# A change to a kernel

A Trainium2 kernel in raw Bass. Each change is traced through the code before it is run; then its result is given, and at the end why.

## The reference

~~~python
import numpy as np
import jax
import jax.numpy as jnp
def _softmax(x, axis=-1):
    return jax.nn.softmax(x, axis=axis)
def _gelu(x):
    return jax.nn.gelu(x, approximate=True)
def _silu(x):
    return jax.nn.silu(x)
def _sigmoid(x):
    return jax.nn.sigmoid(x)
def _layernorm(x, axis=-1, eps=1e-05):
    m = jnp.mean(x, axis=axis, keepdims=True)
    v = jnp.var(x, axis=axis, keepdims=True)
    return (x - m) / jnp.sqrt(v + eps)
def _scatter_add(tgt, idx, src, axis=0):
    return tgt.at[idx].add(src)
def _segment_sum(src, seg, n):
    return jax.ops.segment_sum(src, seg, n)
kernel_name = 'mk_rec_standalone_d1_rec_r8_607844'
def setup_inputs(seed: int=0):
    np.random.seed(seed)
    _w = jnp.asarray
    def _rec_inputs():
        import jax
        import jax.numpy as jnp
        _rk = jax.random.key(seed)
        r_feature_emb = -0.000292821 + 1.00034 * jax.random.normal(jax.random.fold_in(_rk, 1), (2048, 32, 64), jnp.float32)
        return r_feature_emb
    r_feature_emb = _rec_inputs()
    def _L0_rec_setup():
        import jax, jax.numpy as jnp
        import numpy as np
        NUM_FIELDS = 32
        EMBED_DIM = 64
        INTERACT_DIM = NUM_FIELDS * (NUM_FIELDS - 1) // 2
        key = jax.random.key(seed)
        k1, k2 = jax.random.split(key)
        feature_emb = jax.random.normal(k1, (256, NUM_FIELDS, EMBED_DIM), dtype=jnp.float32)
        std = float(np.sqrt(2.0 / (EMBED_DIM + EMBED_DIM)))
        bilinear_W = jax.random.normal(k2, (INTERACT_DIM, EMBED_DIM, EMBED_DIM), dtype=jnp.float32) * std
        return {'feature_emb': feature_emb, 'bilinear_W': bilinear_W}
    _L0_rec_all = _L0_rec_setup()
    _L0_rec_in = {k: v for k, v in _L0_rec_all.items() if k in ('bilinear_W',)}
    del _L0_rec_all
    return {'r_feature_emb': r_feature_emb, 'L0_rec_bilinear_W': _L0_rec_in['bilinear_W']}
def reference(r_feature_emb, L0_rec_bilinear_W):
    import jax
    import jax.numpy as jnp
    def _L0_rec_ref(feature_emb, bilinear_W):
        import jax, jax.numpy as jnp
        import numpy as np
        NUM_FIELDS = 32
        EMBED_DIM = 64
        INTERACT_DIM = NUM_FIELDS * (NUM_FIELDS - 1) // 2
        nf = feature_emb.shape[1]
        i_idx, j_idx = jnp.triu_indices(nf, k=1)
        v_i = feature_emb[:, i_idx, :]
        v_j = feature_emb[:, j_idx, :]
        proj = jnp.einsum('bpd,pde->bpe', v_i, bilinear_W)
        return proj * v_j
    y = _L0_rec_ref(r_feature_emb, L0_rec_bilinear_W)
    return y
_drawn_inputs = setup_inputs
def setup_inputs(seed=0):
    import zlib
    import numpy as np
    out = dict(_drawn_inputs(seed))
    spreads = {}
    factors = {}
    for name, (base, spread) in spreads.items():
        noise = np.random.default_rng([zlib.crc32(name.encode()), seed]).standard_normal(out[name].shape)
        drawn = base * np.exp(spread * noise) if base else spread * noise
        out[name] = jnp.asarray(drawn.astype(out[name].dtype))
    for name, factor in factors.items():
        out[name] = (out[name] * factor).astype(out[name].dtype)
    return out
~~~

## The kernel

This version passes the check below.

~~~python
import numpy as np
import concourse.bass as bass
from concourse import mybir
from contextlib import ExitStack
def bilinear_interaction_kernel(
    nc: bass.Bass,
    x: bass.AP,
    w_common: bass.AP,
    w_next: bass.AP,
    out: bass.AP,
):
    fp32 = mybir.dt.float32
    fp32r = mybir.dt.float32r
    ALU = mybir.AluOpType
    B, F, D = x.shape
    PAIRS = F * (F - 1) // 2
    ROWS = 128
    TILES = B // ROWS
    DUOS = F // 2
    BANK = 512
    PER_BANK = BANK // D
    SLOT_BANKS = 2
    SLOTS = 3
    TURN_BANKS = 2
    XT_DUOS = 4
    AHEAD = 2
    SPLITS = 2
    RAWS = 2
    STAGES = 5
    CHUNK_PAIRS = F - 1
    def pairs_of(field):
        return F - 1 - field
    def first_pair(field):
        return sum(pairs_of(f) for f in range(field))
    def fields_of(k):
        return [f for f in (2 * k, 2 * k + 1) if pairs_of(f)]
    SINGLE = 14
    units = []
    for field in range(F - 1):
        n = pairs_of(field)
        cut = n if n <= SINGLE else (n + 1) // 2
        units.append((field, 0, cut))
        if cut < n:
            units.append((field, cut, n - cut))
    UNITS = len(units)
    assert UNITS % SLOTS == 0 and max(n for _, _, n in units) <= SLOT_BANKS * PER_BANK
    chunks = []
    for field in range(F - 1):
        if chunks and sum(pairs_of(f) for f in chunks[-1]) + pairs_of(field) <= CHUNK_PAIRS:
            chunks[-1].append(field)
        else:
            chunks.append([field])
    CHUNKS = len(chunks)
    chunk_of = {f: c for c, fields in enumerate(chunks) for f in fields}
    chunk_units = [sum(chunk_of[f] <= c for f, _, _ in units) for c in range(CHUNKS)]
    ROUNDS = CHUNKS // STAGES
    assert CHUNKS % STAGES == 0 and DUOS % XT_DUOS == 0 and DUOS % SPLITS == 0
    x_v = x.rearrange("(t b) f d -> t b (f d)", b=ROWS)
    out_v = out.rearrange("(t b) p d -> t b (p d)", b=ROWS)
    with ExitStack() as ctx:
        def sb(name, shape, dt=fp32):
            return ctx.enter_context(nc.sbuf_tensor(name, shape, dt))
        def sem(name):
            return ctx.enter_context(nc.semaphore(name))
        w_sb = sb("w_sb", [2 * D, PAIRS * D], fp32r)
        w_raw = [sb(f"w_raw{r}", [2 * D, (F - 1) * D]) for r in range(RAWS)]
        x_sb = [sb(f"x_sb{s}", [ROWS, F * D]) for s in range(2)]
        x_hi = [sb(f"x_hi{g}", [ROWS, 2, 2, D], fp32r) for g in range(SPLITS)]
        x_lo = [sb(f"x_lo{g}", [ROWS, 2, 2, D]) for g in range(SPLITS)]
        xT = [sb(f"xT{q}", [2 * D, 2 * 2 * ROWS], fp32r) for q in range(XT_DUOS)]
        stage = [sb(f"stage{s}", [ROWS, CHUNK_PAIRS * D]) for s in range(STAGES)]
        ident = sb("ident", [ROWS, ROWS])
        slot = [ctx.enter_context(nc.psum_tensor(f"slot{s}", [ROWS, SLOT_BANKS * BANK], fp32))
                for s in range(SLOTS)]
        turn_bank = [ctx.enter_context(nc.psum_tensor(f"turn_bank{s}", [ROWS, BANK], fp32))
                     for s in range(TURN_BANKS)]
        ident_zero = sem("ident_zero")
        ident_ready = sem("ident_ready")
        raw_loaded = [sem(f"raw_loaded{r}") for r in range(RAWS)]
        w_hi_ready = sem("w_hi_ready")
        w_ready = sem("w_ready")
        x_loaded = [sem(f"x_loaded{s}") for s in range(2)]
        x_hi_ready = sem("x_hi_ready")
        x_lo_ready = sem("x_lo_ready")
        turned = sem("turned")
        xT_ready = sem("xT_ready")
        products_ready = sem("products_ready")
        units_done = sem("units_done")
        stored = [sem(f"stored{s}") for s in range(STAGES)]
        block = ctx.enter_context(nc.Block())
        def over_tiles(eng, tile):
            tile(0, 1, 0)
            with eng.Fori(0, TILES // 2 - 1) as i:
                tile(2 * i + 1, i + 1, 1)
                tile(2 * i + 2, i + 2, 0)
            tile(TILES - 1, TILES // 2, 1)
        def duo_twice(s, k):
            fields = x_sb[s][:, 2 * k * D:2 * (k + 1) * D].rearrange("b (f d) -> b f d", d=D)
            return fields.unsqueeze(2).to_broadcast([ROWS, 2, 2, D])
        def wrapped(t, loads, s, k):
            if k < DUOS:
                return t, loads, s, k
            return None if is_last(t) else (t + 1, loads + s, 1 - s, k - DUOS)
        def is_first(t):
            return isinstance(t, int) and t == 0
        def is_last(t):
            return isinstance(t, int) and t == TILES - 1
        def loads_of_raw(k):
            return sum(16 * len(fields_of(m)) for m in range(k % RAWS, k + 1, RAWS))
        @block.sync
        def _(sp):
            def load_x(t, s):
                sp.dma_start(x_sb[s][:, :], x_v[t, :, :]).then_inc(x_loaded[s], 16)
            def load_w(k):
                if k >= RAWS:
                    sp.wait_ge(w_ready, k - RAWS + 1)
                n = pairs_of(2 * k)
                raw = w_raw[k % RAWS]
                if n > 1:
                    c = sum(pairs_of(2 * m + 1) for m in range(k))
                    sp.dma_start(raw[:, D:n * D],
                                 w_common[:, c:c + n - 1, :].rearrange("r n d -> r (n d)")
                                 ).then_inc(raw_loaded[k % RAWS], 16)
                sp.dma_start(raw[0:D, 0:D], w_next[:, k, :]).then_inc(raw_loaded[k % RAWS], 16)
            load_x(0, 0)
            load_w(0)
            load_w(1)
            load_x(1, 1)
            load_w(2)
            load_w(3)
            def tile(t, loads, s):
                if not is_first(t) and not is_last(t):
                    sp.wait_ge(units_done, UNITS * t)
                    load_x(t + 1, 1 - s)
                w_next_duo = 2 * RAWS
                for c, fields in enumerate(chunks):
                    sp.wait_ge(units_done, UNITS * t + chunk_units[c])
                    a, n = first_pair(fields[0]) * D, sum(pairs_of(f) for f in fields) * D
                    sp.dma_start(out_v[t, :, a:a + n], stage[c % STAGES][:, 0:n]).then_inc(stored[c % STAGES], 16)
                    while is_first(t) and w_next_duo < DUOS and 2 * (w_next_duo - 2 * RAWS) + 1 <= fields[-1]:
                        load_w(w_next_duo)
                        w_next_duo += 1
            over_tiles(sp, tile)
            for s in range(STAGES):
                sp.wait_ge(stored[s], 16 * ROUNDS * TILES)
        @block.gpsimd
        def _(pool):
            nc.gpsimd.memset(ident[:, :], 0.0).then_inc(ident_zero, 1)
            pool.wait_ge(ident_zero, 1)
            nc.gpsimd.affine_select(out=ident[:, :], in_=ident[:, :], compare_op=ALU.not_equal, fill=1.0,
                                    base=0, pattern=[[-1, ROWS]], channel_multiplier=1).then_inc(ident_ready, 1)
            def tile(t, loads, s):
                for k in range(DUOS):
                    pool.wait_ge(x_hi_ready, DUOS * t + k + 1)
                    nc.gpsimd.tensor_tensor(x_lo[k % SPLITS][:, :, :, :], duo_twice(s, k),
                                            x_hi[k % SPLITS][:, :, :, :].bitcast(fp32),
                                            ALU.subtract).then_inc(x_lo_ready, 1)
            over_tiles(pool, tile)
        @block.scalar
        def _(act):
            def split_x(t, loads, s, k):
                if k == 0:
                    act.wait_ge(x_loaded[s], 16 * loads)
                if not is_first(t) or k >= SPLITS:
                    act.wait_ge(turned, DUOS * t + k - SPLITS + 1)
                nc.scalar.copy(x_hi[k % SPLITS][:, :, :, :], duo_twice(s, k)).then_inc(x_hi_ready, 1)
            def copy_turn(t, k):
                act.wait_ge(turned, DUOS * t + k + 1)
                n = 2 * ROWS * len(fields_of(k))
                nc.scalar.copy(xT[k % XT_DUOS][:, 0:n], turn_bank[k % TURN_BANKS][:, 0:n]).then_inc(xT_ready, 1)
            def split_w(k):
                act.wait_ge(raw_loaded[k % RAWS], loads_of_raw(k))
                for field in fields_of(k):
                    r = D * (field % 2)
                    a, n = first_pair(field) * D, pairs_of(field) * D
                    done = nc.scalar.copy(w_sb[r:r + D, a:a + n], w_raw[k % RAWS][r:r + D, r:r + n])
                done.then_inc(w_hi_ready, 1)
            def step(t, loads, s, k):
                if at := wrapped(t, loads, s, k):
                    copy_turn(at[0], at[3])
                if at := wrapped(t, loads, s, k + SPLITS):
                    split_x(*at)
            for k in range(SPLITS):
                split_x(0, 1, 0, k)
            for k in range(AHEAD):
                split_w(k)
                step(0, 1, 0, k)
            def tile(t, loads, s):
                for k in range(DUOS):
                    if is_first(t) and k + AHEAD < DUOS:
                        split_w(k + AHEAD)
                    step(t, loads, s, k + AHEAD)
            over_tiles(act, tile)
        @block.tensor
        def _(pe):
            pe.wait_ge(ident_ready, 1)
            def turn(t, k):
                pe.wait_ge(x_lo_ready, DUOS * t + k + 1)
                if not is_first(t) or k >= TURN_BANKS:
                    pe.wait_ge(xT_ready, DUOS * t + k - TURN_BANKS + 1)
                for m in range(len(fields_of(k))):
                    x_parts = x_lo[k % SPLITS][:, m, :, :], x_hi[k % SPLITS][:, m, :, :].bitcast(fp32)
                    for h, part in enumerate(x_parts):
                        c = (2 * m + h) * ROWS
                        done = nc.tensor.transpose(turn_bank[k % TURN_BANKS][:, c:c + ROWS],
                                                   part.rearrange("b r d -> b (r d)"), ident[:, :])
                done.then_inc(turned, 1)
            def products(t, number, field, first, n):
                if not is_first(t) or number >= SLOTS:
                    pe.wait_ge(units_done, UNITS * t + number - SLOTS + 1)
                k = field // 2
                for h in range(2):
                    c = (2 * (field % 2) + h) * ROWS
                    for lo in range(0, n, PER_BANK):
                        hi = min(n, lo + PER_BANK)
                        a = first_pair(field) + first
                        done = nc.tensor.matmul(slot[number % SLOTS][:, lo * D:hi * D],
                                                xT[k % XT_DUOS][:, c:c + ROWS],
                                                w_sb[:, (a + lo) * D:(a + hi) * D],
                                                start=(h == 0), stop=(h == 1))
                done.then_inc(products_ready, 1)
            for k in range(AHEAD):
                turn(0, k)
            def tile(t, loads, s):
                for k in range(DUOS):
                    if at := wrapped(t, loads, s, k + AHEAD):
                        turn(at[0], at[3])
                    pe.wait_ge(xT_ready, DUOS * t + k + 1)
                    if is_first(t):
                        pe.wait_ge(w_ready, k + 1)
                    for number, (field, first, n) in enumerate(units):
                        if field // 2 == k:
                            products(t, number, field, first, n)
            over_tiles(pe, tile)
        @block.vector
        def _(dve):
            def split_w(k):
                dve.wait_ge(w_hi_ready, k + 1)
                for field in fields_of(k):
                    r = D * (field % 2)
                    a, n = first_pair(field) * D, pairs_of(field) * D
                    done = nc.vector.tensor_tensor(w_sb[D - r:2 * D - r, a:a + n], w_raw[k % RAWS][r:r + D, r:r + n],
                                                   w_sb[r:r + D, a:a + n].bitcast(fp32), ALU.subtract)
                done.then_inc(w_ready, 1)
            for k in range(AHEAD):
                split_w(k)
            def tile(t, loads, s):
                dve.wait_ge(x_loaded[s], 16 * loads)
                for number, (field, first, n) in enumerate(units):
                    c = chunk_of[field]
                    if field == chunks[c][0] and first == 0 and (not is_first(t) or c >= STAGES):
                        dve.wait_ge(stored[c % STAGES], 16 * (ROUNDS * t + c // STAGES))
                    dve.wait_ge(products_ready, UNITS * t + number + 1)
                    a = first_pair(field) + first - first_pair(chunks[c][0])
                    j = field + 1 + first
                    nc.vector.tensor_tensor(stage[c % STAGES][:, a * D:(a + n) * D],
                                            slot[number % SLOTS][:, 0:n * D],
                                            x_sb[s][:, j * D:(j + n) * D], ALU.mult).then_inc(units_done, 1)
                    if is_first(t) and field % 2 and first + n == pairs_of(field) and field // 2 + AHEAD < DUOS:
                        split_w(field // 2 + AHEAD)
            over_tiles(dve, tile)
def kernel(r_feature_emb, L0_rec_bilinear_W):
    import concourse.bacc as _bacc
    from concourse import mybir as _mybir
    from concourse.bass_utils import run_bass_kernel_spmd as _run
    x = np.ascontiguousarray(r_feature_emb)
    w = np.asarray(L0_rec_bilinear_W)
    F = x.shape[1]
    number = {}
    for i in range(F):
        for j in range(i + 1, F):
            number[i, j] = len(number)
    even = [number[2 * k, j] for k in range(F // 2) for j in range(2 * k + 2, F)]
    odd = [number[2 * k + 1, j] for k in range(F // 2) for j in range(2 * k + 2, F)]
    nxt = [number[2 * k, 2 * k + 1] for k in range(F // 2)]
    w_common = np.ascontiguousarray(np.concatenate([w[even].transpose(1, 0, 2), w[odd].transpose(1, 0, 2)], axis=0))
    w_next = np.ascontiguousarray(w[nxt].transpose(1, 0, 2))
    nc = _bacc.Bacc("TRN2", target_bir_lowering=False, num_devices=1)
    arrays, args = {}, []
    for name, a in (("x", x), ("w_common", w_common), ("w_next", w_next)):
        arrays[name] = a
        args.append(nc.dram_tensor(name, a.shape, _mybir.dt.from_np(a.dtype), kind="ExternalInput").ap())
    out = nc.dram_tensor("out", (x.shape[0], len(number), x.shape[2]), _mybir.dt.from_np(x.dtype),
                         kind="ExternalOutput").ap()
    bilinear_interaction_kernel(nc, *args, out)
    r = _run(nc, [arrays], core_ids=[0])
    return r.results[0]["out"]
~~~

## The check

Each version is built for the chip and then run in the instruction-level simulator with its race detector on. The run must end, and the outputs must be finite and agree with the reference within bounds. A version can fail by a data race, a semaphore race, a deadlock, NaN or inf, wrong values, a read of memory that it has not written, or a refusal by the build. The simulator fills memory that was never written with NaN and refuses most reads of bytes that still belong to an earlier tile.

## Change 1, to the kernel above

~~~diff
--- before.py
+++ after.py
@@ -44,6 +44,14 @@
             units.append((field, cut, n - cut))
     UNITS = len(units)
     assert UNITS % SLOTS == 0 and max(n for _, _, n in units) <= SLOT_BANKS * PER_BANK
+    HELP_EVERY = 8
+    helped = [number for number in range(UNITS) if number % HELP_EVERY == HELP_EVERY // 2]
+    HELPED = len(helped)
+    def own_before(number):
+        return number - helped_before(number)
+    def helped_before(number):
+        return sum(h < number for h in helped)
+    OWN = own_before(UNITS)
     chunks = []
     for field in range(F - 1):
         if chunks and sum(pairs_of(f) for f in chunks[-1]) + pairs_of(field) <= CHUNK_PAIRS:
@@ -78,14 +86,18 @@
         ident_ready = sem("ident_ready")
         raw_loaded = [sem(f"raw_loaded{r}") for r in range(RAWS)]
         w_hi_ready = sem("w_hi_ready")
-        w_ready = sem("w_ready")
+        even_w_ready = sem("even_w_ready")
+        odd_rest_ready = sem("odd_rest_ready")
+        odd_w_ready = sem("odd_w_ready")
         x_loaded = [sem(f"x_loaded{s}") for s in range(2)]
         x_hi_ready = sem("x_hi_ready")
         x_lo_ready = sem("x_lo_ready")
         turned = sem("turned")
         xT_ready = sem("xT_ready")
         products_ready = sem("products_ready")
-        units_done = sem("units_done")
+        own_done = sem("own_done")
+        helped_copied = sem("helped_copied")
+        helped_done = sem("helped_done")
         stored = [sem(f"stored{s}") for s in range(STAGES)]
         block = ctx.enter_context(nc.Block())
         def over_tiles(eng, tile):
@@ -97,6 +109,14 @@
         def duo_twice(s, k):
             fields = x_sb[s][:, 2 * k * D:2 * (k + 1) * D].rearrange("b (f d) -> b f d", d=D)
             return fields.unsqueeze(2).to_broadcast([ROWS, 2, 2, D])
+        def place_of(field, first, n):
+            c = chunk_of[field]
+            a = first_pair(field) + first - first_pair(chunks[c][0])
+            return stage[c % STAGES][:, a * D:(a + n) * D]
+        def wait_for_stage(eng, t, field):
+            c = chunk_of[field]
+            if not is_first(t) or c >= STAGES:
+                eng.wait_ge(stored[c % STAGES], 16 * (ROUNDS * t + c // STAGES))
         def wrapped(t, loads, s, k):
             if k < DUOS:
                 return t, loads, s, k
@@ -113,7 +133,8 @@
                 sp.dma_start(x_sb[s][:, :], x_v[t, :, :]).then_inc(x_loaded[s], 16)
             def load_w(k):
                 if k >= RAWS:
-                    sp.wait_ge(w_ready, k - RAWS + 1)
+                    sp.wait_ge(even_w_ready, k - RAWS + 1)
+                    sp.wait_ge(odd_w_ready, k - RAWS + 1)
                 n = pairs_of(2 * k)
                 raw = w_raw[k % RAWS]
                 if n > 1:
@@ -122,19 +143,24 @@
                                  w_common[:, c:c + n - 1, :].rearrange("r n d -> r (n d)")
                                  ).then_inc(raw_loaded[k % RAWS], 16)
                 sp.dma_start(raw[0:D, 0:D], w_next[:, k, :]).then_inc(raw_loaded[k % RAWS], 16)
+            load_w(0)
             load_x(0, 0)
-            load_w(0)
             load_w(1)
             load_x(1, 1)
             load_w(2)
             load_w(3)
             def tile(t, loads, s):
                 if not is_first(t) and not is_last(t):
-                    sp.wait_ge(units_done, UNITS * t)
                     load_x(t + 1, 1 - s)
                 w_next_duo = 2 * RAWS
                 for c, fields in enumerate(chunks):
-                    sp.wait_ge(units_done, UNITS * t + chunk_units[c])
+                    own = OWN * t + own_before(chunk_units[c])
+                    if helped_before(chunk_units[c]) > (helped_before(chunk_units[c - 1]) if c else 0):
+                        of_helped = HELPED * t + helped_before(chunk_units[c]) if is_first(t) or is_last(t) else sp.to_reg(HELPED * t + helped_before(chunk_units[c]))
+                        sp.wait_ge(own_done, own)
+                        sp.wait_ge(helped_done, of_helped)
+                    else:
+                        sp.wait_ge(own_done, own)
                     a, n = first_pair(fields[0]) * D, sum(pairs_of(f) for f in fields) * D
                     sp.dma_start(out_v[t, :, a:a + n], stage[c % STAGES][:, 0:n]).then_inc(stored[c % STAGES], 16)
                     while is_first(t) and w_next_duo < DUOS and 2 * (w_next_duo - 2 * RAWS) + 1 <= fields[-1]:
@@ -149,12 +175,37 @@
             pool.wait_ge(ident_zero, 1)
             nc.gpsimd.affine_select(out=ident[:, :], in_=ident[:, :], compare_op=ALU.not_equal, fill=1.0,
                                     base=0, pattern=[[-1, ROWS]], channel_multiplier=1).then_inc(ident_ready, 1)
+            def split_w(k):
+                if len(fields_of(k)) == 2:
+                    pool.wait_ge(w_hi_ready, k + 1)
+                    field = 2 * k + 1
+                    a, n = first_pair(field) * D, pairs_of(field) * D
+                    raw = w_raw[k % RAWS][D:2 * D, D:D + n]
+                    nc.gpsimd.tensor_tensor(raw, raw, w_sb[D:2 * D, a:a + n].bitcast(fp32),
+                                            ALU.subtract).then_inc(odd_rest_ready, 1)
+            def split_x(t, loads, s, k):
+                pool.wait_ge(x_hi_ready, DUOS * t + k + 1)
+                nc.gpsimd.tensor_tensor(x_lo[k % SPLITS][:, :, :, :], duo_twice(s, k),
+                                        x_hi[k % SPLITS][:, :, :, :].bitcast(fp32),
+                                        ALU.subtract).then_inc(x_lo_ready, 1)
+            def help_with(t, s, number, field, first, n):
+                pool.wait_ge(helped_copied, HELPED * t + helped_before(number) + 1)
+                at, j = place_of(field, first, n), field + 1 + first
+                nc.gpsimd.tensor_tensor(at, at, x_sb[s][:, j * D:(j + n) * D], ALU.mult).then_inc(helped_done, 1)
+            for k in range(SPLITS):
+                split_x(0, 1, 0, k)
+            for k in range(AHEAD):
+                split_w(k)
+                split_x(0, 1, 0, k + SPLITS)
             def tile(t, loads, s):
                 for k in range(DUOS):
-                    pool.wait_ge(x_hi_ready, DUOS * t + k + 1)
-                    nc.gpsimd.tensor_tensor(x_lo[k % SPLITS][:, :, :, :], duo_twice(s, k),
-                                            x_hi[k % SPLITS][:, :, :, :].bitcast(fp32),
-                                            ALU.subtract).then_inc(x_lo_ready, 1)
+                    if is_first(t) and k + AHEAD < DUOS:
+                        split_w(k + AHEAD)
+                    if at := wrapped(t, loads, s, k + AHEAD + SPLITS):
+                        split_x(*at)
+                    for number, (field, first, n) in enumerate(units):
+                        if field // 2 == k and number in helped:
+                            help_with(t, s, number, field, first, n)
             over_tiles(pool, tile)
         @block.scalar
         def _(act):
@@ -175,21 +226,38 @@
                     a, n = first_pair(field) * D, pairs_of(field) * D
                     done = nc.scalar.copy(w_sb[r:r + D, a:a + n], w_raw[k % RAWS][r:r + D, r:r + n])
                 done.then_inc(w_hi_ready, 1)
+            def finish_w(k):
+                if len(fields_of(k)) == 2:
+                    act.wait_ge(odd_rest_ready, k + 1)
+                    field = 2 * k + 1
+                    a, n = first_pair(field) * D, pairs_of(field) * D
+                    nc.scalar.copy(w_sb[0:D, a:a + n], w_raw[k % RAWS][D:2 * D, D:D + n]).then_inc(odd_w_ready, 1)
+            def help_with(t, number, field, first, n):
+                wait_for_stage(act, t, field)
+                act.wait_ge(products_ready, UNITS * t + number + 1)
+                nc.scalar.copy(place_of(field, first, n), slot[number % SLOTS][:, 0:n * D]).then_inc(helped_copied, 1)
             def step(t, loads, s, k):
                 if at := wrapped(t, loads, s, k):
                     copy_turn(at[0], at[3])
                 if at := wrapped(t, loads, s, k + SPLITS):
                     split_x(*at)
+            split_w(0)
             for k in range(SPLITS):
                 split_x(0, 1, 0, k)
-            for k in range(AHEAD):
-                split_w(k)
-                step(0, 1, 0, k)
+            step(0, 1, 0, 0)
+            split_w(1)
+            step(0, 1, 0, 1)
+            finish_w(0)
             def tile(t, loads, s):
                 for k in range(DUOS):
                     if is_first(t) and k + AHEAD < DUOS:
                         split_w(k + AHEAD)
                     step(t, loads, s, k + AHEAD)
+                    if is_first(t) and k + 1 < DUOS:
+                        finish_w(k + 1)
+                    for number, (field, first, n) in enumerate(units):
+                        if field // 2 == k and number in helped:
+                            help_with(t, number, field, first, n)
             over_tiles(act, tile)
         @block.tensor
         def _(pe):
@@ -206,8 +274,14 @@
                                                    part.rearrange("b r d -> b (r d)"), ident[:, :])
                 done.then_inc(turned, 1)
             def products(t, number, field, first, n):
-                if not is_first(t) or number >= SLOTS:
-                    pe.wait_ge(units_done, UNITS * t + number - SLOTS + 1)
+                before = number - SLOTS
+                if (before % UNITS) in helped:
+                    if not is_first(t) or before >= 0:
+                        pe.wait_ge(helped_copied, HELPED * t + helped_before(before) + 1 if before >= 0 else
+                                   HELPED * (t - 1) + helped_before(before + UNITS) + 1)
+                elif not is_first(t) or before >= 0:
+                    pe.wait_ge(own_done, OWN * t + own_before(before) + 1 if before >= 0 else
+                               OWN * (t - 1) + own_before(before + UNITS) + 1)
                 k = field // 2
                 for h in range(2):
                     c = (2 * (field % 2) + h) * ROWS
@@ -226,36 +300,30 @@
                     if at := wrapped(t, loads, s, k + AHEAD):
                         turn(at[0], at[3])
                     pe.wait_ge(xT_ready, DUOS * t + k + 1)
-                    if is_first(t):
-                        pe.wait_ge(w_ready, k + 1)
                     for number, (field, first, n) in enumerate(units):
                         if field // 2 == k:
+                            if is_first(t) and first == 0:
+                                pe.wait_ge((even_w_ready, odd_w_ready)[field % 2], k + 1)
                             products(t, number, field, first, n)
             over_tiles(pe, tile)
         @block.vector
         def _(dve):
             def split_w(k):
                 dve.wait_ge(w_hi_ready, k + 1)
-                for field in fields_of(k):
-                    r = D * (field % 2)
-                    a, n = first_pair(field) * D, pairs_of(field) * D
-                    done = nc.vector.tensor_tensor(w_sb[D - r:2 * D - r, a:a + n], w_raw[k % RAWS][r:r + D, r:r + n],
-                                                   w_sb[r:r + D, a:a + n].bitcast(fp32), ALU.subtract)
-                done.then_inc(w_ready, 1)
+                a, n = first_pair(2 * k) * D, pairs_of(2 * k) * D
+                nc.vector.tensor_tensor(w_sb[D:2 * D, a:a + n], w_raw[k % RAWS][0:D, 0:n],
+                                        w_sb[0:D, a:a + n].bitcast(fp32), ALU.subtract).then_inc(even_w_ready, 1)
             for k in range(AHEAD):
                 split_w(k)
             def tile(t, loads, s):
                 dve.wait_ge(x_loaded[s], 16 * loads)
                 for number, (field, first, n) in enumerate(units):
-                    c = chunk_of[field]
-                    if field == chunks[c][0] and first == 0 and (not is_first(t) or c >= STAGES):
-                        dve.wait_ge(stored[c % STAGES], 16 * (ROUNDS * t + c // STAGES))
-                    dve.wait_ge(products_ready, UNITS * t + number + 1)
-                    a = first_pair(field) + first - first_pair(chunks[c][0])
-                    j = field + 1 + first
-                    nc.vector.tensor_tensor(stage[c % STAGES][:, a * D:(a + n) * D],
-                                            slot[number % SLOTS][:, 0:n * D],
-                                            x_sb[s][:, j * D:(j + n) * D], ALU.mult).then_inc(units_done, 1)
+                    if number not in helped:
+                        wait_for_stage(dve, t, field)
+                        dve.wait_ge(products_ready, UNITS * t + number + 1)
+                        j = field + 1 + first
+                        nc.vector.tensor_tensor(place_of(field, first, n), slot[number % SLOTS][:, 0:n * D],
+                                                x_sb[s][:, j * D:(j + n) * D], ALU.mult).then_inc(own_done, 1)
                     if is_first(t) and field % 2 and first + n == pairs_of(field) and field // 2 + AHEAD < DUOS:
                         split_w(field // 2 + AHEAD)
             over_tiles(dve, tile)
~~~

### Trace

1. Hunks in order.
- Constants: `helped`, `HELPED`, `OWN`, `own_before`, `helped_before`.
- Semaphores: `w_ready` splits into `even_w_ready`, `odd_rest_ready`, `odd_w_ready`; `units_done` into `own_done`, `helped_copied`, `helped_done`.
- Helpers `place_of`, `wait_for_stage` (`stage`, `stored`).
- Sync: `load_w` waits on two semaphores; `load_w(0)` goes first; the wait before `load_x(t + 1, 1 - s)` is removed; stores wait on `own_done` and `helped_done`.
- GpSimd: new `split_w` (in place on `w_raw`), `help_with` (in place on `stage`), `split_x` moved four duos ahead.
- Scalar: `finish_w` (writes `w_sb[0:D]`), `help_with` (`slot` to `stage`), new prologue.
- Tensor: slot wait chosen by `before`; W wait per field.
- Vector: `split_w` for even fields only; helped units skipped.

2. Counts. Fields 0..16 have 31..15 pairs, two units each (0..33); fields 17..30 are units 34..47. `helped` = 4, 12, 20, 28, 36, 44, fields 2, 6, 10, 14, 19, 27, duos 1, 3, 5, 7, 9, 13. HELPED = 6, OWN = 42. Chunks: fields 0..15 alone (c 0..15), then [16,17], [18,19], [20,21,22], [23..30]; 20 chunks, ROUNDS = 4.

3. Removed wait before `load_x`. Is `x_sb[1 - s]` overwritten while tile t-1 reads it? The sync queue has just passed, for chunk 19 of tile t-1, `own = OWN * t + own_before(chunk_units[c])` = 42(t-1)+42, and `helped_before(48)` = 6 > `helped_before` of chunk 18's end (5), so also `helped_done` >= 6t. All Vector and GpSimd multiplies of t-1 are complete. The `split_x` reads of t-1 precede its last products through `x_lo_ready`, `turned`, `xT_ready`. Splits of tile t read `x_sb[s]`. These two store waits cover what the removed one did. GpSimd's reads of `x_sb[s]` follow `x_hi_ready`, behind Scalar's `x_loaded` wait.

4. `load_w`. `odd_w_ready` counts duos 0..14 (duo 15 holds only field 30): 15. The highest `load_w` wait is k = 15: 14. `finish_w(k)` follows `odd_rest_ready`, so GpSimd's write and Scalar's read of `w_raw` end before the reload; Vector's read is under `even_w_ready`. Tensor's highest odd wait is field 29, value 15, reachable.

5. W values and operands. GpSimd's `raw` and `w_sb[D:2 * D, ...]` both start at partition 64, all SBUF; rows 64..127, columns D.. are loaded by the `w_common` DMA, and `w_hi_ready` follows `raw_loaded`. Vector reads rows 0..63 of `raw`, disjoint. `finish_w` copies the remainder to `w_sb[0:D]`, as the old subtract did. It reads from partition 64 and writes from 0; the Trainium skill does not say that ScalarE cannot do so, and this stays an open point, not a finding.

6. Slots. `products(number)` waits for the reader of unit `number - 3`. Number 7: before = 4, `helped_copied` >= 6t+1. Number 0: before = -3, unit 45, `own_done` >= 42(t-1)+39+1 = 42t-2, the increment of unit 45 (47 gives 42t). Each semaphore has one incrementing engine. For units fewer than three apart, Scalar and Vector read different slots, so different banks; in one slot, the next reader waits for `products_ready`, which follows TensorE's wait for the previous reader.

7. Stage. Unit 4: Scalar waits `stored`, then `products_ready`, copies; GpSimd waits `helped_copied`, multiplies; chunk 2's store waits `helped_done` >= 6t+1. Unit 36 lies in chunk 17, value 5; unit 44 in chunk 19, value 6. Vector writes other columns of the same stage. Vector's `stored` wait value is unchanged, only repeated.

8. `xT` reuse. `copy_turn(k + 2)` overwrites `xT[(k-2) % 4]`; `turn(k + 2)` is issued after duo k-1's products on TensorE, where the Trainium skill (TensorE: Matmul & The Clock Gate) states matmuls complete in program order. Unchanged.

9. Cycles in a steady tile. GpSimd iteration k: `split_x(k + 4)`, then help of duo k. `split_x(k + 4)` needs `x_hi_ready` from Scalar's `step(k + 2)`, which needs `turned` of k+2, which needs GpSimd's split k+2 from iteration k-2. Scalar's help of duo k needs products of duo k, issued right after `turn(k + 2)`. Unit 4's wait is on unit 1. Scalar iteration k+1 needs `turn(k + 3)`, issued after all of duo k's units; unit 7 waits for the copy of unit 4, in the same iteration 1, which precedes it. Unit 44 (field 27, duo 13): unit 47 is duo 15, later. The `stored` wait for chunk c needs chunk c-5 only. At k = 12, Scalar needs `x_loaded` of t+1, issued at the start of sync's tile t. These all resolve.

10. Prologue. Scalar: `split_w(0)`, splits 0, 1, `step(0)` (needs `turned` 1; GpSimd split 0 done), split 2, `split_w(1)`, `step(1)`, split 3, `finish_w(0)`. GpSimd: splits 0, 1, `split_w(0)`, split 2, `split_w(1)`, split 3. `x_lo[0]` rewrite at split 2 follows `x_hi_ready` 3, behind `turned` 1. Sync: `load_w(2)` waits `odd_w_ready` 1 from `finish_w(0)`, and even 1 from Vector's prologue; both arrive.

11. First tile, iteration 0. Scalar: `split_w(2)` needs `load_w(2)`, available. `step(2)` needs `turn(0, 2)`, needing `x_lo_ready` 3 and `xT_ready` 1: available. `finish_w(1)` needs `odd_rest_ready` 2, from the GpSimd prologue. Sync's `load_w(3)` then passes (even 2 from Vector's prologue). Iteration 1: `split_w(3)`, `step(3)` needs `turn(3)`, after duo 0's products; unit 3 needs Vector's unit 0; fine. `finish_w(2)` needs GpSimd's `split_w(2)` of iteration 0; fine. Help of unit 4 needs even 2 and own unit 1.

12. First tile, later loads. `load_w(m)` is issued once `2(m-4)+1 <= fields[-1]`: after the store of field 2m-7, duo m-4. It waits even and odd m-1, duo m-2. Vector's `split_w(m-2)` comes after duo m-4's last unit and needs Scalar's `split_w(m-2)` of iteration m-4. `finish_w(m-2)` is in Scalar iteration m-3, after `split_w(m-1)` (needs `load_w(m-1)`, earlier) and `step(m-1)` (needs `turn(m-1)`, after duo m-4). While sync blocks, stores from duo m-3 are held, but nothing before `finish_w(m-2)` needs them. GpSimd's `split_w(m-2)` is in iteration m-4, behind help of duo m-5. The last, `load_w(15)`, needs field 23 and so follows chunk 19's store, which needs every unit, including unit 47 (field 30), whose W comes from `load_w(15)`. Testing: the condition is 2·11+1 = 23 <= `fields[-1]`; chunk 18 ends at 22.

13. That count conflicts with the passing code, so chunks are recounted. Pairs: field 16 has 15, and field 15 has 16; 16+15 = 31 fits, so [15,16]. Then 14+13 = [17,18]; 12+11 = [19,20] (+10 = 33 too many); 10+9+8 = [21,22,23]; 7+..+1 = 28, [24..30]. Fifteen singles plus five: 20. `load_w(15)` follows chunk 18, `load_w(14)` too (21 > 20). Steps 3 and 7 hold: unit 36 in chunk 17, unit 44 in chunk 19.

14. Merged chunks. `load_w(14)` needs duo 11 (field 23) complete. Scalar needs it at iteration 12, after `finish_w(12)` in iteration 11: fine. `load_w(13)` follows chunk 17 (fields 19, 20; duo 10), needing `helped_done` 5 and unit 37. Scalar needs it at iteration 11; duo 10 needs only iterations up to 9. `load_w(12)` follows chunk 16 (field 18, duo 9), needed at iteration 10; even 10 comes from Vector after field 15. `load_w(11)` follows chunk 15 (field 16, duo 8), needed at iteration 9; duo 8's `xT` and W come earlier. No cycle.

15. Forecast. No certain fault. The riskiest access is the unguarded `load_x`, closed by chunk 19's `own_done` and `helped_done` waits. Open points: `sp.to_reg` and register use in the loop, and the partition shift in `finish_w`. A pass is expected.

Verdict before the run: it passes the check (chance of passing: 66 in 100).

### Result

The version failed with a data race.

~~~text
RaceCondition: Serialization hazard (Pool instruction with Q7 core 4 reading SBUF partitions 64-79 then Pool instruction with Q7 core 0 reading SBUF partitions 64-79): the earlier instruction is Pool instruction #9 and engine Pool is only synchronized with Pool instructions through #5 when the current instruction issues; two Q7 cores both reading, or both writing, the same 16 SBUF partitions at the same time can corrupt data and hang the Pool engine (seen on trn2 hardware). Make the Pool engine wait for the earlier instruction's completion before it issues the current one.
Earlier instruction:
I-609 :  PL TensorTensor wait:S[x_hi_ready]>=2 out=[dt.float32@x_lo1_set:[[256, 128], [1, 256]]] in=[dt.float32@x_sb0_set+128:[[2048, 128], [64, 2], [0, 2], [1, 64]], dt.float32@x_hi1_set:[[256, 128], [1, 256]]] op=AluOpType.subtract  update:S[x_lo_ready]++1
Current instruction:
I-611 :  PL TensorTensor wait:S[w_hi_ready]>=1 out=[dt.float32@w_raw0_set+127040:[[1984, 64], [1, 1920]]] in=[dt.float32@w_raw0_set+127040:[[1984, 64], [1, 1920]], dt.float32@w_sb_set+2033600:[[31744, 64], [1, 1920]]] op=AluOpType.subtract  update:S[odd_rest_ready]++1
~~~

## Trying a fix

The message names Pool's `split_x` of duo 1 (#9), whose `x_sb0` and `x_hi1` reads start at partition 0, so core 4 serves partitions 64-79. The current instruction is the added `split_w(0)`, whose operands `w_raw[...][D:2 * D, ...]` and `w_sb[D:2 * D, ...]` start at 64, so core 0 serves them. `split_w` waits only for Scalar's `w_hi_ready`, not for Pool's own work. The slip recurs in both directions: each `split_w` meets earlier splits or helps, and each following `split_x` meets it. Entering `split_w(k)`, Pool has issued `k + SPLITS` splits and the helps of duos below `k - AHEAD`. The repair below waits for both counts before, and `odd_rest_ready` after. Inside `split_w`, three waits cover every call; the full-width instructions need none among themselves.

~~~diff
--- before.py
+++ after.py
@@ -178,4 +178,8 @@
             def split_w(k):
                 if len(fields_of(k)) == 2:
+                    pool.wait_ge(x_lo_ready, k + SPLITS)
+                    helps = sum(units[number][0] // 2 < k - AHEAD for number in helped)
+                    if helps:
+                        pool.wait_ge(helped_done, helps)
                     pool.wait_ge(w_hi_ready, k + 1)
                     field = 2 * k + 1
@@ -184,4 +188,5 @@
                     nc.gpsimd.tensor_tensor(raw, raw, w_sb[D:2 * D, a:a + n].bitcast(fp32),
                                             ALU.subtract).then_inc(odd_rest_ready, 1)
+                    pool.wait_ge(odd_rest_ready, k + 1)
             def split_x(t, loads, s, k):
                 pool.wait_ge(x_hi_ready, DUOS * t + k + 1)
~~~

Every switch between core mappings now has a completion wait on each side. The counts are 2 and 3 in the prologue, then 4 to 16 for duos 2 to 14, with all those splits already issued; the help counts likewise name issued instructions. The waits therefore add no dependence on another engine's later work. The remaining risk is a second fault hidden behind the first, in the loop's register counts or the copy across partitions in `finish_w`; the traced orders make a pass likely. Chance of passing: 82 in 100.

The patched version passed the check.

The pass bears out the cause: the completion waits on both sides of `split_w` cure the overlap in the simulator, and the patched version was not run on a chip. They give up overlap between GpSimd neighbours in the prologue and first tile. The `helped_done` wait decides only where a help comes directly before, at k = 4, 6, 8, 10 and 12; no run tested it alone. The same waits could stand at the calls of `split_w`.

## Why change 1 failed

The rule comes from the message: two Q7 cores must not read, or write, the same 16 partitions at once, even at different bytes. Before the change every GpSimd instruction spanned 128 partitions, so each core kept its own. The Trainium skill (GPSIMD Engine Reference) agrees that consecutive Pool instructions are no barrier between cores. The message reports corruption and hangs on trn2.

The trace in hindsight. Step 5 stopped short at "GpSimd's `raw` and `w_sb[D:2 * D, ...]` both start at partition 64, all SBUF". It checked operand placement and data flow, and did not ask whether GpSimd neighbours on different bytes need a wait. Step 10 wrote the order "splits 0, 1, `split_w(0)`, split 2" without comparing partition ranges. Reading that order as a fault takes the message's rule.

Step 14 names the wrong count in "even 10 comes from Vector after field 15": a count of 10 does come then, but `load_w(12)` waits for 11, which Vector's `split_w(10)` gives after field 17; no cycle follows. The wrong chunks of steps 2 and 12 were corrected in step 13. The risks of step 15, the unguarded `load_x`, `sp.to_reg` and the shift in `finish_w`, all stand in the patched version, which passed.

To carry over. The start partition of an operand decides which core serves which partitions. When a change puts a GpSimd compute instruction among others whose operands start elsewhere, see whether two different cores would both read, or both write, the same 16 partitions. Where they would, check that GpSimd waits for the earlier instruction's completion before it issues the later one, on both sides of the added instruction and even where the bytes are disjoint.
